# A change to a kernel

A Trainium2 kernel in raw Bass. Each change is traced through the code before it is run; then its result is given, and at the end why.

## The inputs

From the reference program:

~~~python
kernel_name = 'mk_hybrid_d1_jaxref_r4_5c9068'
~~~

The reference program's inputs, by name, type and shape:

~~~text
L0_attn_a_x: float32 [4, 1024, 256]
L0_attn_a_ln_gamma: float32 [256]
L0_attn_a_ln_beta: float32 [256]
L0_attn_a_w_qkv: float32 [256, 768]
L0_attn_a_b_qkv: float32 [768]
L0_attn_a_w_out: float32 [256, 256]
L0_attn_a_b_out: float32 [256]
L0_attn_b_Wk: float32 [64, 256]
L0_attn_b_Wv: float32 [64, 256]
L0_attn_b_Wq: float32 [64, 256]
L0_attn_b_Wo: float32 [256, 64]
L0_attn_b_ckw: float32 [64, 4]
L0_attn_b_ckb: float32 [64]
L0_attn_b_cvw: float32 [64, 4]
L0_attn_b_cvb: float32 [64]
L0_attn_b_cqw: float32 [64, 4]
L0_attn_b_cqb: float32 [64]
L0_attn_b_mW1: float32 [64, 64]
L0_attn_b_mW2: float32 [64, 64]
L0_attn_b_aW: float32 [64, 256]
L0_attn_b_ab: float32 [64]
L0_attn_b_eW: float32 [64, 256]
L0_attn_b_eb: float32 [64]
L0_attn_b_tW: float32 [64, 256]
L0_attn_b_tb: float32 [64]
L0_attn_b_norm_g: float32 [256]
L0_attn_b_gW: float32 [256, 256]
L0_attn_b_gb: float32 [256]
L0_ffn_weight: float32 [256, 256]
~~~

## The kernel

This version passes the check below. Parts that the changes do not touch are left out, as marked.

~~~python
from contextlib import ExitStack
import numpy as np
import concourse.bass as bass
from concourse import mybir
ALU = mybir.AluOpType
ACT = mybir.ActivationFunctionType
AX = mybir.AxisListType
F32 = mybir.dt.float32
F32R = mybir.dt.float32r
P = 128
B, T, C = 4, 1024, 256
TOK = B * T
H, HD = 16, 16
CH = C // P
CHUNK = 512
NCH = TOK // CHUNK
TPC = CHUNK // P
# ... lines 18 to 20 left out
class Steps:
    def __init__(self, eng, sem):
        self.eng, self.sem, self.base, self.k = eng, sem, 0, 0
    def at(self, base):
        self.base, self.k = base, 0
    def did(self, ins):
        self.k += 1
        ins.then_inc(self.sem, 1)
# ... lines 29 to 33 left out
NCOLS = 20
# ... lines 35 to 38 left out
def moments(dve, steps, src, stats, mv, ready, passed):
    n = src.shape[1]
    for i in range(n):
        steps.did(dve.bn_stats(stats[:, i, :], src[:, i, :]))
# ... lines 43 to 45 left out
        ins = dve.bn_aggr(mv[:, i, :], stats[:, i, :])
    ins.then_inc(ready, 1)
def normalise(dve, src, mv, rstd, dst, ready):
    n = src.shape[1]
    for i in range(n):
        ins = dve.tensor_scalar(dst[:, i, :], src[:, i, :], mv[:, i, 0:1], rstd[:, i:i + 1], ALU.subtract, ALU.mult)
# ... lines 52 to 59 left out
def inverse_deviation(pool, steps, var, const, tmp, rstd, ready):
    steps.did(pool.tensor_tensor(tmp, var, scalar(const, S_LN_EPS, tmp.shape), ALU.add))
# ... lines 62 to 64 left out
NG = B * H // GH
# ... lines 66 to 78 left out
def r32(ap):
    return ap.bitcast(F32R)
# ... lines 81 to 86 left out
def load_stacks(sp, qk_parts, stacks, g, slot):
    for qk, stack, part in ((0, stacks["q"], Q_PART), (1, stacks["k"], K_PART)):
        src = qk_parts[qk, bass.ds(g * CG, CG)].rearrange("(hp par d) a t -> par d a hp t", par=2, d=HD)
        for par, base in enumerate(BASES):
            for i in range(PAIRS):
                sp.dma_start(stack[slot][base + i * HD:base + (i + 1) * HD], src[par][:, part[i]]).then_inc(stacks["loaded"][slot], 16)
def project(nc, cols, rows, const, w, qk_parts, stacks, v_all, x_all, heads):
    with ExitStack() as ctx:
        def sb(name, shape, dt=F32):
            return ctx.enter_context(nc.sbuf_tensor("p1_" + name, shape, dt))
        sems = []
        ctx.callback(retire, nc, sems)
        def sem(name):
            sems.append(nc.alloc_semaphore("p1_" + name))
            return sems[-1]
        hT, hT_lo = sb("hT", [P, 2, CH, CHUNK]), [sb(f"hT_lo{i}", [P, CH, CHUNK]) for i in range(2)]
        wq = v_all[:, NG // 2:NG // 2 + 3].rearrange("p g k c -> p (g k c)").rearrange("p (g n) -> p g n", g=CH)
        h = [tile[:].rearrange("p a (b c) -> p (a b) c", c=C) for tile in heads["inverse"]]
        wq_hi, wq_lo = sb("wq_hi", [P, CH, 3 * C]), sb("wq_lo", [P, CH, 3 * C])
# ... lines 106 to 110 left out
        small, ones = sb("small", [P, 8]), sb("ones", [P, P])
        size, wt, beta = (v_all[:, i].rearrange("p (g k) c -> p g (k c)", g=CH) for i in range(NG - 3, NG))
        beta = beta[:, :, 0:P]
        ps_t = ctx.enter_context(nc.psum_tensor("ps_t", [P, CH, CHUNK], F32))
        ps_qk = ctx.enter_context(nc.psum_tensor("ps_qk", [P, 4, CHUNK], F32))
        ps_v = ctx.enter_context(nc.psum_tensor("ps_v", [P, 2, 2, C], F32))
# ... lines 117 to 131 left out
        def _(sp):
# ... lines 133 to 138 left out
            for n in range(NCH):
# ... lines 140 to 151 left out
                for j in range(4):
                    sp.wait_ge(lo_ready, 4 * n + j + 1)
                    dst = qk_parts[j // 2, C * b + P * (j % 2):C * b + P * (j % 2) + P, :, half * CHUNK:(half + 1) * CHUNK]
# ... lines 155 to 160 left out
        def _(pool):
# ... lines 162 to 164 left out
            for tile, value in ((ident[:], 0.0), (ones[:], 1.0), (ln_mul[:, 0:1], 1.0), (ln_mul[:, 1:2], 1.0 + LN_EPS),
                                (ln_add[:, 0:1], LN_EPS), (ln_add[:, 1:2], LN_EPS ** 2)):
                made.did(pool.memset(tile, value))
            for j, value in enumerate(SCALARS):
                made.did(pool.memset(const["scalars"][:, j:j + 1], value))
            made.settle()
            made.did(pool.affine_select(out=ident[:], in_=ident[:], compare_op=ALU.not_equal, fill=1.0, base=0,
                                        pattern=[[-1, P]], channel_multiplier=1))
            made.did(pool.memset(const["zeros"][:], 0.0))
            def deviation(n):
# ... lines 175 to 177 left out
                steps.did(pool.tensor_tensor(tmp[:, n], v, wide(ln_mul[:]), ALU.mult))
                steps.settle()
                steps.did(pool.tensor_tensor(tmp[:, n], tmp[:, n], wide(ln_add[:]), ALU.add))
# ... lines 181 to 184 left out
                steps.did(pool.tensor_tensor(tmp[:, n, 0], mv[:, n, :, 0], rstd[:, n, 0], ALU.mult))
                steps.settle()
                pool.tensor_tensor(shift[:, n], scalar(const, S_ZERO, [P, TPC]), tmp[:, n, 0], ALU.subtract).then_inc(sums_ready, 1)
# ... lines 188 to 190 left out
            for tile, value in ((const["minus_ident"], 0.0), (i2, 0.0), (const["mean"], 1.0 / HALF), (const["signed_mean"], 1.0 / HALF), (const["ab_init"], 0.0)):
                made.did(pool.memset(tile[:], value))
            made.settle()
            made.did(pool.affine_select(out=const["minus_ident"][:], in_=const["minus_ident"][:], compare_op=ALU.not_equal, fill=-1.0, base=0,
# ... lines 195 to 199 left out
            for lo in (0, HALF):
                part = slice(lo, lo + HALF)
                made.did(pool.affine_select(out=i2[part], in_=i2[part], compare_op=ALU.not_equal, fill=1.0, base=0,
                                            pattern=[[-1, HALF]], channel_multiplier=1))
                made.settle()
            made.did(pool.memset(const["ab_init"][LO], 1.0))
            made.did(pool.memset(const["signed_mean"][HI], -1.0 / HALF))
# ... lines 207 to 215 left out
        def _(dve):
            steps, ternary = Steps(dve, own), Steps(dve, ternary_steps)
# ... lines 218 to 225 left out
            def lower_weights():
                dve.wait_ge(vec_in, 16)
                dve.wait_ge(consts, 11)
                for c in range(CH):
                    dve.tensor_scalar(beta[:, c], ones[:], cols[:, COL_BETA + c:COL_BETA + c + 1], None, ALU.mult).then_inc(beta_ready, 1)
                for c in range(CH):
                    dve.wait_ge(whi_ready, c + 1)
                    dve.scalar_tensor_tensor(out=r32(wq_lo[:, c]), in0=wq[:, c], scalar=cols[:, COL_GAMMA + c:COL_GAMMA + c + 1],
                                             in1=wq_hi[:, c], op0=ALU.mult, op1=ALU.subtract).then_inc(wlo_ready, 1)
            def lower_rows(n):
                if n > 1:
                    dve.wait_ge(v_ready, 2 * (n - 1))
                for c in range(CH):
                    dve.wait_ge(hT_ready, CH * n + c + 1)
                    dve.tensor_tensor(r32(hT_lo[n % 2][:, c]), ps_t[:, c], hT[:, n % 2, c], ALU.subtract).then_inc(hTlo_ready, 1)
            def column_bias():
                dve.wait_ge(col_bias, 1)
                dve.tensor_tensor(cols[:, COL_BQK:COL_BQK + 4], cols[:, COL_BQK:COL_BQK + 4], ps_v[:, 0, 1, 0:4], ALU.add).then_inc(col_biased, 1)
# ... lines 244 to 248 left out
            def left(n, j):
                dve.wait_ge(hi_ready, 4 * n + j + 1)
                dve.scalar_tensor_tensor(out=r32(parts[:, n % 2, j, 1]), in0=ps_qk[:, j], scalar=cols[:, COL_BQK + j:COL_BQK + j + 1],
                                         in1=parts[:, n % 2, j, 0], op0=ALU.add, op1=ALU.subtract).then_inc(lo_ready, 1)
# ... lines 253 to 261 left out
            def ternary_weight():
                dve.wait_ge(total, 1)
                ternary.did(dve.tensor_scalar(small[:, 1:2], ps_v[:, 0, 0, 0:1], 1.0 / (C * C), 1e-5, ALU.mult, ALU.max))
                ternary.settle()
                dve.sem_inc(scale_taken, 1)
# ... lines 267 to 276 stand in the diff
            lower_weights()
            lower_rows(0)
            column_bias()
            norm(2)
            put_h(1)
            ternary_weight()
            ternary.settle()
# ... lines 284 to 297 left out
            ternary.settle()
        @block.scalar
        def _(act):
            act.dma_start(cols[:], w["cols"]).then_inc(vec_in, 16)
            act.dma_start(wt, w["w_ffn"].rearrange("(g p) n -> p g n", p=P)).then_inc(wt_in, 16)
            act.dma_start(wq, w["w_qkv"].rearrange("(g p) n -> p g n", p=P)).then_inc(wq_in, 16)
            act.dma_start(rows[:].rearrange("p a c -> p (a c)"), w["row_vectors"].to_broadcast([P, 4 * C])).then_inc(rows_in, 16)
            def turned(n):
# ... lines 306 to 308 left out
                for c in range(CH):
                    act.activation(r32(hT[:, n % 2, c]), ps_t[:, c], ACT.Copy).then_inc(hT_ready, 1)
            def plus_y(n):
                act.wait_ge(sums_ready, 2 * n + 2)
                act.wait_ge(h_ready, n + 1)
                for i in range(TPC):
                    at = x_all[:, TPC * n + i]
                    ins = act.activation(at, at, ACT.Identity, bias=shift[:, n, i:i + 1], scale=gain[:, n, i:i + 1])
                ins.then_inc(x_taken, 1)
            def splits(n):
                for j in range(4):
# ... lines 320 to 322 left out
                    act.activation(r32(parts[:, n % 2, j, 0]), ps_qk[:, j], ACT.Identity,
                                   bias=cols[:, COL_BQK + j:COL_BQK + j + 1]).then_inc(hi_ready, 1)
            act.wait_ge(wt_in, 16)
            act.activation(size, wt, ACT.Abs, accum_out=small[:, 0:1]).then_inc(row_sums, 1)
            act.wait_ge(vec_in, 16)
            act.wait_ge(wq_in, 16)
            for c in range(CH):
                act.activation(r32(wq_hi[:, c]), wq[:, c], ACT.Identity, scale=cols[:, COL_GAMMA + c:COL_GAMMA + c + 1]).then_inc(whi_ready, 1)
# ... lines 331 to 340 left out
        def _(pe):
            def transposes(n):
# ... lines 343 to 345 left out
                for c in range(CH):
                    for i in range(TPC):
                        ins = pe.transpose(ps_t[:, c, i * P:(i + 1) * P], h[n % 2][:, i, c * P:(c + 1) * P], const["ident"][:])
# ... lines 349 to 352 left out
            def queries_keys(n):
                pe.wait_ge(hT_ready, CH * (n + 1))
                for j in range(4):
                    if n:
                        pe.wait_ge(lo_ready, 4 * (n - 1) + j + 1)
                    for k, (wt_k, rows_k) in enumerate(parts_of(n)):
# ... lines 359 to 362 left out
                        for c in range(CH):
                            ins = pe.matmul(ps_qk[:, j], r32(wt_k[:, c, j * P:(j + 1) * P]), r32(rows_k[:, c]),
                                            start=k == 0 and c == 0, stop=k == 2 and c == CH - 1)
                    ins.then_inc(qk_ready, 1)
            def values(n):
                for i in range(TPC):
                    if n and i % 2 == 0:
                        pe.wait_ge(v_taken, 2 * (n - 1) + i // 2 + 1)
                    for k, (wt_k, rows_k) in enumerate(parts_of(n)):
                        for c in range(CH):
                            ins = pe.matmul(ps_v[:, i // 2, i % 2], r32(rows_k[:, c, i * P:(i + 1) * P]), r32(wt_k[:, c, 2 * C:]),
# ... lines 374 to 376 left out
            def biases():
# ... lines 378 to 383 left out
                for c in range(CH):
                    ins = pe.matmul(ps_v[:, 1, 1], beta[:, c], wq[:, c, 2 * C:], start=c == 0, stop=c == CH - 1)
# ... lines 386 to 388 left out
            pe.matmul(ps_v[:, 0, 0, 0:1], ones[:], small[:, 0:1], start=True, stop=True).then_inc(total, 1)
# ... lines 390 to 414 left out
def divide_heads(pool, heads, n):
    pool.wait_ge(heads["loaded"][n % 2], 16 * 2 * CH * (n // 2 + 1))
    o = heads["o"][n % 2]
    pool.tensor_tensor(o[:], o[:], heads["inverse"][n % 2][:], ALU.mult).then_inc(heads["divided"], 1)
def attend(nc, rows, const, x_all, qk_parts, stacks, v_all, oT, inverse, heads):
    with ExitStack() as ctx:
        def sb(name, shape, dt=F32):
            return ctx.enter_context(nc.sbuf_tensor(name, shape, dt))
        def sem(name):
            return ctx.enter_context(nc.semaphore("p2_" + name))
# ... lines 425 to 450 left out
        def _(sp):
            def place_max(g, slot, qc):
# ... lines 453 to 457 left out
                for par, base in enumerate(BASES):
# ... lines 459 to 496 left out
        def _(pool):
# ... lines 498 to 505 left out
            for n in range(NCH):
                at = x_all[:, TPC * n:TPC * n + TPC]
                pool.tensor_tensor(at, at, rows[:, ROW_BOUT:ROW_BOUT + 1].to_broadcast([P, TPC, C]), ALU.add).then_inc(bias_added, 1)
# ... lines 509 to 513 left out
            pool.tensor_tensor(const["w_gate"][:], const["w_gate"][:], norm_g.to_broadcast([P, CH, C]), ALU.mult).then_inc(bias_added, 1)
            pool.tensor_tensor(rows[:, ROW_GB:ROW_GB + 1], rows[:, ROW_GB:ROW_GB + 1], norm_g, ALU.mult).then_inc(bias_added, 1)
# ... lines 516 to 520 left out
        def _(act):
            act.sem_inc(exp_done, S_RING)
            def take_o(g, qc):
                act.wait_ge(pv_done, UNITS * g + KT * (qc + 1) + 2)
                act.wait_ge(o_out[qc], 16 * g)
                act.activation(o_sb[qc][:], ps_o[:], ACT.Copy).then_inc(o_taken, 1)
            def group(g, u, first=False):
                for qc in range(QC):
                    for kt in range(KT):
# ... lines 530 to 532 left out
                        for h in range(GH):
                            act.wait_ge(s_ready, GH * n + h + 1)
                            act.activation(prob[at % P_RING][:, h], ps_s[:, (GH * at + h) % S_RING],
                                           ACT.Exp, scale=HD ** -0.5).then_inc(exp_done, 1)
# ... lines 537 to 546 left out
        def _(dve):
            steps = Steps(dve, own)
            def maxima(g, qc):
# ... lines 550 to 556 left out
                steps.did(dve.tensor_tensor(maxm[:].rearrange("p (hp par t) -> p hp t par", hp=HP, par=2), by_head[:, :, :, 0], by_head[:, :, :, 1], ALU.max))
                steps.settle()
                steps.did(dve.tensor_scalar(r32(neg[:, 0]), maxm[:], -1.0, None, ALU.mult))
                steps.settle()
                steps.did(dve.scalar_tensor_tensor(out=neg[:, 1], in0=maxm[:], scalar=-1.0, in1=neg[:, 0],
# ... lines 562 to 579 left out
        def _(pe):
            pe.sem_inc(pv_done, 2)
            def score_for_max(g, slot, qc, i):
# ... lines 583 to 587 left out
                ins = pe.matmul(ps_m[:, i // 2 % M_PAIRS, i % 2], r32(q_st[slot][base:base + MROW, hp, q0:q0 + P]),
                          r32(k_st[slot][base:base + MROW, hp, kc * CHUNK:(kc + 1) * CHUNK]), start=True, stop=True)
                if i % 2:
                    ins.then_inc(m_ready, 1)
            def score(g, slot, qc, kt, h):
# ... lines 593 to 597 left out
                pe.matmul(ps_s[:, (GH * (UNITS * slot + KT * qc + kt) + h) % S_RING], r32(k_st[slot][rows, pair, kt * P:(kt + 1) * P]),
                          r32(q_st[slot][rows, pair, qc * CHUNK:(qc + 1) * CHUNK]), start=True, stop=True).then_inc(s_ready, 1)
# ... lines 600 to 613 left out
            def weigh_last(g, u, qc, kt, half, first):
                if kt:
                    weigh(g, u, qc, kt - 1, half)
                elif qc:
                    weigh(g, u, 0, KT - 1, half)
                elif not first:
# ... lines 620 to 652 left out
HALF = 64
LO, HI = slice(0, HALF), slice(HALF, P)
MC = 128
# ... lines 656 to 658 left out
def mix(nc, const, cols, oT, inverse, heads, x_all, gate_all, mem):
    with ExitStack() as ctx:
        def sb(name, shape, dt=F32):
            return ctx.enter_context(nc.sbuf_tensor("p3_" + name, shape, dt))
        def sem(name):
            return ctx.enter_context(nc.semaphore("p3_" + name))
        def two(name, shape):
            return [sb(f"{name}{s}", shape) for s in range(2)]
        w_out, w_t, w_p, w_gate = const["w_out"], const["ternary"], const["w_p"], const["w_gate"]
        o = heads["o"]
        hT, zT = two("hT", [P, CH, CHUNK]), two("zT", [P, CH, CHUNK])
        z, hid = sb("z", [P, TPC, C]), sb("hid", [P, TPC, C])
# ... lines 671 to 679 left out
        ab, C_, G, aqb = two("ab", [P, CHUNK]), two("C", [P, CHUNK]), two("G", [P, CHUNK]), two("aqb", [P, CHUNK])
        kce, vT, small = two("kce", [P, TPC, P]), two("vT", [P, TPC, HALF]), two("small", [P, TPC, 6])
        late, per_head = slice(B - 1, B), P // H
        late_sums = sb("late_sums", [P, T // per_head])
        ps_a = ctx.enter_context(nc.psum_tensor("p3_a", [P, 2, 2, C], F32))
        ps_t = ctx.enter_context(nc.psum_tensor("p3_t", [P, CH, CHUNK], F32))
# ... lines 686 to 688 left out
        var_z, rstd_z, z_ready, zT_turned, zT_ready = map(sem, ("var_z", "rstd_z", "z", "zT_in_psum", "zT"))
# ... lines 690 to 693 left out
        conv, kv_ready, kv_taken, kq_ready, g_ready = map(sem, ("convolved", "kvT_in_psum", "kT_and_vT", "kq_in_psum", "G"))
# ... lines 695 to 703 left out
        def valid(n):
            return 0 <= n < NCH
        block = ctx.enter_context(nc.Block())
        @block.sync
        def _(sp):
# ... lines 709 to 713 left out
            def store_scans(n):
# ... lines 715 to 717 left out
                sp.dma_start(mem["C"][:, at], C_[s][:]).then_inc(early_out[s], 16)
            def store_late(n):
                s, at, tiles = n % 2, slice(CHUNK * n, CHUNK * (n + 1)), slice(TPC * n, TPC * (n + 1))
                sp.wait_ge(g_ready, n + 1)
# ... lines 722 to 726 left out
                sp.dma_start(mem["small"][:, tiles], small[s][:]).then_inc(late_out[s], 16)
# ... lines 728 to 754 left out
        def _(pool):
            steps = Steps(pool, own_p)
            pool.memset(fz[LO], 0.0).then_inc(zeros_set, 1)
            for before, _, _, part in convolutions:
                pool.memset(before[0][part, 0:HALO], 0.0).then_inc(zeros_set, 1)
# ... lines 760 to 762 left out
            def memory_terms(n):
# ... lines 764 to 768 left out
                pool.tensor_tensor(aqb[s][:], ab[s][:], q_c[s][:], ALU.mult).then_inc(aqb_ready, 1)
                pool.wait_ge(kv_taken, n + 1)
                for j in range(2):
                    last = small[s][:, :, j:j + 1].to_broadcast([P, TPC, HALF])
                    ins = pool.tensor_tensor(kce[s][:, :, j * HALF:(j + 1) * HALF], kT[:], last, ALU.mult)
# ... lines 774 to 787 left out
        def _(act):
            def project_copies(n):
                s = n % 2
                theta_b = cols[HI, COL_THETA_B:COL_THETA_B + 1]
# ... lines 792 to 794 left out
                act.activation(pre[0][s][:, HALO:], ps_p[:, 0], ACT.Copy).then_inc(p_taken, 1)
# ... lines 796 to 800 left out
                act.activation(pre[1][s][LO, HALO:], ps_p[LO, 1], ACT.Copy).then_inc(p_taken, 1)
# ... lines 802 to 804 left out
                act.activation(sig_ea[:], ps_p[:, 2], ACT.Sigmoid, bias=cols[:, COL_GATE_B:COL_GATE_B + 1]).then_inc(p_taken, 1)
                act.wait_ge(sig_ready, 2 * n + 1)
                act.activation(sig_t[HI], sig_t[HI], ACT.Sigmoid).then_inc(sig_ready, 1)
            def oldest_taps(n):
                s = n % 2
                act.wait_ge(p_taken, 3 * n + 2)
                if s:
                    for before, _, _, part in convolutions:
                        act.activation(before[1][part, 0:HALO], before[0][part, CHUNK:], ACT.Copy).then_inc(halo_set, 1)
# ... lines 814 to 818 left out
                for before, after, col, part in convolutions:
                    act.activation(after[s][part], before[s][part, 0:CHUNK], ACT.Identity, bias=cols[part, col + 4:col + 5],
                                   scale=cols[part, col:col + 1]).then_inc(pre_ready, 1)
# ... lines 822 to 824 left out
            def means(n):
# ... lines 826 to 829 left out
                act.activation(eta[s][:], ps_p[:, 0], ACT.Copy, scale=0.9, bias=0.05).then_inc(gate_ready, 1)
                act.wait_ge(mean_ready, 2 * n + 2)
                act.activation(keep[s][:], ps_p[:, 1], ACT.Copy, scale=-0.1, bias=1.0).then_inc(gate_ready, 1)
            def theta(n):
# ... lines 834 to 836 left out
                act.activation(small[n % 2][:, :, SMALL_THETA], ps_p[:, 1, 0:TPC], ACT.Copy, scale=0.02).then_inc(th_taken, 1)
            def keys_values(n):
# ... lines 839 to 846 left out
                act.activation(vT[s][:], kv[:, 1], ACT.Copy)
                act.activation(kT[:], kv[:, 0], ACT.Copy).then_inc(kv_taken, 1)
                act.wait_ge(kv_taken, n + 1)
                for i in range(TPC):
                    act.activation(squares[:, i], kT[:, i], ACT.Square, scale=0.2,
                                   accum_out=small[s][:, i, SMALL_K2:SMALL_K2 + 1]).then_inc(k2_ready, 1)
            def take_gates(n):
                for k in range(2):
                    act.wait_ge(gates_ready, 2 * n + k + 1)
                    act.activation(gate_all[:, TPC * n + 2 * k:TPC * n + 2 * k + 2], ps_a[:, k], ACT.Copy).then_inc(gate_taken, 1)
            def copy_zT(n):
# ... lines 858 to 864 stand in the diff
                    act.wait_ge(gates_ready, 2 * (n - 2) + 2)
                act.activation(hT[n % 2][:], ps_t[:], ACT.Copy).then_inc(hT_ready, 1)
            act.wait_ge(zeros_set, 3)
            for it in ITERATIONS:
                if valid(it + 1):
# ... lines 870 to 885 left out
        def _(dve):
# ... lines 887 to 898 left out
            def add_ffn(n):
                dve.wait_ge(z_ready, n + 1)
                for k in range(2):
                    dve.wait_ge(f_ready, 2 * n + k + 1)
                    dve.tensor_tensor(x_of(n, 2 * k, 2 * k + 2), x_of(n, 2 * k, 2 * k + 2), ps_a[:, k], ALU.add).then_inc(x2_ready, 1)
                dve.wait_ge(x2_ready, 2 * n + 2)
                moments(dve, steps_h, x_of(n), stats[:, n % 2, 1], mv[:, n % 2, 1], var_h, passed)
# ... lines 906 to 910 left out
            def tap(n, j):
# ... lines 912 to 916 left out
                for before, after, col, part in convolutions:
                    ins = dve.scalar_tensor_tensor(out=after[s][part], in0=before[s][part, j:j + CHUNK], scalar=cols[part, col + j:col + j + 1],
                                                   in1=after[s][part], op0=ALU.mult, op1=ALU.add)
                    if j < HALO:
                        steps_c.did(ins)
                    else:
                        ins.then_inc(conv, 1)
            def scan_decays(n):
                s = n % 2
                dve.wait_ge(gate_ready, 2 * n + 2)
                for i in range(TPC):
                    c = slice(i * MC, (i + 1) * MC)
                    dve.tensor_tensor_scan(fz[HI, i], eta[s][HI, c], const["zeros"][HI], 1.0, ALU.mult, ALU.add)
                    ins = dve.tensor_tensor_scan(E[:, i], eta[s][:, c], const["minus_ident"][:], 0.0, ALU.mult, ALU.add)
                steps_s.did(ins)
            def scan_keeps(n):
# ... lines 933 to 938 left out
                for i in range(TPC):
                    c = slice(i * MC, (i + 1) * MC)
                    dve.tensor_tensor_scan(ab[s][:, c], keep[s][:, c], fz[:, i], const["ab_init"][:, 0:1], ALU.mult, ALU.add)
                    ins = dve.tensor_tensor_scan(C_[s][:, c], keep[s][:, c], E[:, i], 0.0, ALU.mult, ALU.add)
                steps_s.did(ins)
# ... lines 944 to 946 left out
                dve.tensor_copy(small[s][:, :, 0:1], c_v[:, :, MC - 1:])
                dve.tensor_copy(small[s][:, :, 1:2], E[:, :, MC - 1:])
                dve.tensor_copy(small[s][:, :, 2:3], ab_v[:, :, MC - 1:])
                dve.tensor_copy(small[s][:, :, 3:4], fz[:, :, MC - 1:]).then_inc(scanned, 1)
            def products_of_keys(n):
                s = n % 2
                dve.wait_ge(kq_ready, n + 1)
                dve.tensor_tensor(G[s][:], ps_p[:, 2], C_[s][:], ALU.mult).then_inc(g_ready, 1)
            dve.wait_ge(zeros_set, 3)
            for it in ITERATIONS:
# ... lines 957 to 968 left out
                if valid(it + 2):
                    add_ffn(it + 2)
# ... lines 971 to 977 left out
            dve.wait_ge(g_ready, NCH)
        @block.tensor
        def _(pe):
# ... lines 981 to 986 left out
            def turn(src, done):
                for c in range(CH):
                    for i in range(TPC):
                        ins = pe.transpose(ps_t[:, c, i * P:(i + 1) * P], src[:, i, c * P:(c + 1) * P], ident[:])
                ins.then_inc(done, 1)
            def out_products(n):
                pe.wait_ge(heads["divided"], n + 1)
                for k in range(2):
                    if valid(n - 3):
                        pe.wait_ge(gate_taken, 2 * (n - 3) + k + 1)
                    elif valid(n - 2):
                        pe.wait_ge(x2_ready, 2 * (n - 2) + k + 1)
                    elif n:
                        pe.wait_ge(x1_ready, 2 * (n - 1) + k + 1)
                    token_products(k, o[n % 2], w_out, w_ready)
            def ffn_products(n):
                pe.wait_ge(zT_ready, n + 1)
                for k in range(2):
# ... lines 1005 to 1008 left out
                    token_products(k, zT[n % 2], w_t, f_ready)
# ... lines 1010 to 1016 left out
            def turn_z(n):
# ... lines 1018 to 1020 left out
                elif n:
                    pe.wait_ge(zT_ready, n)
                turn(z, zT_turned)
            def turn_h(n):
                pe.wait_ge(h_ready, n + 1)
                if valid(n + 1):
                    pe.wait_ge(zT_ready, n + 2)
                else:
                    pe.wait_ge(hT_ready, n)
                turn(hid, hT_turned)
            def projections(n):
                pe.wait_ge(hT_ready, n + 1)
                for j in range(3):
# ... lines 1034 to 1037 left out
                    if n > 1 and j == 2:
                        pe.wait_ge(g_ready, n - 1)
# ... lines 1040 to 1042 left out
            def gate_means(n):
                pe.wait_ge(p_taken, 3 * n + 3)
                for j, part in enumerate((LO, HI)):
                    pe.matmul(ps_p[:, j], const["mean"][part], sig_ea[part], start=True, stop=True).then_inc(mean_ready, 1)
            def key_products(n):
# ... lines 1048 to 1054 left out
                if n:
                    pe.wait_ge(g_ready, n)
# ... lines 1057 to 1060 left out
            def theta(n):
                pe.wait_ge(ln_ready, n + 1)
                pe.wait_ge(gate_ready, 2 * n + 2)
                for i in range(TPC):
                    c = slice(i * P, (i + 1) * P)
                    ins = pe.matmul(ps_p[:, 1, i:i + 1], sig_t[:, c], const["signed_mean"][:], start=True, stop=True)
# ... lines 1067 to 1085 left out
def remember(nc, const, rows, w, mem, x_all, gate_all, out):
    with ExitStack() as ctx:
        def sb(name, shape, dt=F32):
            return ctx.enter_context(nc.sbuf_tensor("p4_" + name, shape, dt))
        def sem(name):
            return ctx.enter_context(nc.semaphore("p4_" + name))
        def two(name, shape):
            return [sb(f"{name}{s}", shape) for s in range(2)]
        kF, vF, vT, kce, small = two("kF", [P, B, MC]), two("vF", [P, B, MC]), two("vT", [P, B, HALF]), two("kce", [P, B, P]), two("small", [P, B, 6])
        aqb, G, C_, ab = two("aqb", [P, B, MC]), two("G", [P, B, MC]), two("C", [P, B, MC]), two("ab", [P, B, MC])
        ws1, ws2 = two("ws1", [P, B, P]), two("ws2", [P, B, P])
        aF, g1, g2 = two("aF", [P, B, MC]), two("g1", [P, B, 2, HALF]), two("g2", [P, B, 2, HALF])
        w_o, w_t = const["w_o"], const["ternary"]
        sgF, sgT, aT, ds, u = sb("sgF", [P, B, MC]), sb("sgT", [P, B, HALF]), sb("aT", [P, B, HALF]), sb("ds", [P, B, HALF]), sb("u", [P, B, HALF])
        w2 = sb("w2", [P, B, HALF])
        ace, mixer = sb("ace", [P, B, 2, HALF]), sb("mixer", [P, B, 2, HALF])
        eF, eT, dz = sb("eF", [P, B, MC]), sb("eT", [P, B, HALF]), sb("dz", [P, B, HALF])
# ... lines 1103 to 1109 stand in the diff
        stats, mv, rstd, tmp = sb("stats", [P, B, 6]), sb("mv", [P, B, 2]), sb("rstd", [P, B]), sb("tmp", [P, B])
        bank = [ctx.enter_context(nc.psum_tensor(f"p4_bank{i}", [P, CHUNK], F32)) for i in range(4)]
        ps_o = ctx.enter_context(nc.psum_tensor("p4_o", [P, 2, 2, C], F32))
        ps_g = ctx.enter_context(nc.psum_tensor("p4_g", [P, 2, CHUNK], F32))
        NEAR = slice(0, B * HALF)
        def cols(b, n):
            return slice(b * n, (b + 1) * n)
# ... lines 1117 to 1122 left out
        squares_a, squares_e, norm_ready, pow_ready, g_ready, st_ready, ws_ready = map(sem, (
            "a_norms", "e_norms", "gradient_norms", "inverse_norms", "gradients", "states_in_psum", "states"))
        z2_ready, sg2_ready, h_ready, ah_ready, G2_ready, hab_ready, r_ready, rF_ready = map(sem, (
            "z2_in_psum", "sigmoid_2", "h", "ah_in_psum", "G2", "h_scaled", "r_in_psum", "rF"))
# ... lines 1127 to 1132 stand in the diff
        out_c = out.rearrange("(b c p) n -> c p b n", b=B, p=P)
        x_c, gate_c = ([a[:].rearrange("p (b c) n -> p c b n", b=B)[:, c] for c in range(NM)] for a in (x_all, gate_all))
        def valid(c):
            return 0 <= c < NM
# ... lines 1137 to 1144 left out
        def _(sp):
            def load_chain(c):
# ... lines 1147 to 1150 left out
                for dst, src in ((kF[s][LO], kv[LO]), (vF[s][HI], kv[HI]), (vT[s][:], terms("vT", c)), (kce[s][:], terms("kce", c)), (small[s][:], terms("small", c))):
                    sp.dma_start(dst, src).then_inc(chain_in[s], 16)
            def load_out(c):
# ... lines 1154 to 1156 left out
                for dst, name in ((aqb, "aqb"), (G, "G"), (C_, "C"), (ab, "ab")):
# ... lines 1158 to 1174 left out
        def _(pe):
# ... lines 1176 to 1180 left out
            def c1(c):
# ... lines 1182 to 1186 left out
                each(lambda b: pe.matmul(bank[0][LO, cols(b, MC)], ws1[s][:, b, 0:HALF], kF[s][:, b], start=True, stop=True), z_ready)
                each(lambda b: pe.matmul(bank[1][:, cols(b, HALF)], kF[s][:, b], ws1[s][:, b, 0:HALF], start=True, stop=True), z_ready)
                if c:
                    pe.wait_ge(ws_ready, 2 * c)
                each(lambda b: pe.transpose(bank[2][:, cols(b, HALF)], ws2[s][LO, b], ident[LO, 0:HALF]), z_ready)
            def c2(c):
                s = c % 2
                pe.wait_ge(aF_ready, c + 1)
                each(lambda b: pe.matmul(bank[0][HI, cols(b, MC)], ws2[s][:, b, 0:HALF], aF[s][:, b], start=True, stop=True), p_ready)
                pe.wait_ge(sg_ready, 3 * c + 3)
                each(lambda b: pe.matmul(bank[2][:, cols(b, HALF)], aF[s][:, b], ws2[s][:, b, 0:HALF], start=True, stop=True), p_ready)
            def c3(c):
                pe.wait_ge(aT_ready, c + 1)
                pe.wait_ge(e_ready, 2 * c + 1)
                each(lambda b: pe.matmul(bank[1][:, cols(b, HALF)], eF[:, b], w2[:, b], start=True, stop=True), da_ready)
            def c4(c):
                s = c % 2
                pe.wait_ge(lhs_ready, c + 1)
                for j, (lhs, grad, state) in enumerate(((kce[s], g1[s], ws1[s]), (ace, g2[s], ws2[s]))):
                    pe.wait_ge(g_ready, 2 * c + j + 1)
                    for b in range(B):
                        o_b = bank[2 * j][:, cols(b, P)]
# ... lines 1209 to 1212 left out
            def o1(c):
# ... lines 1214 to 1216 left out
                pe.wait_ge(g_ready, 2 * c + 2)
                for b in range(B):
                    o_b = bank[3][:, cols(b, MC)]
# ... lines 1220 to 1222 left out
            def o2(c):
                pe.wait_ge(h_ready, c + 1)
                each(lambda b: pe.matmul(bank[3][:, cols(b, MC)], aF[c % 2][:, b], h[:, b], start=True, stop=True), ah_ready)
            def o3(c):
# ... lines 1227 to 1229 left out
                for b in range(B):
                    o_b = bank[3][LO, cols(b, MC)]
# ... lines 1232 to 1234 left out
            def o4(c):
                pe.wait_ge(rF_ready, c + 1)
                pe.wait_ge(gated, c)
                each(lambda b: pe.matmul(ps_o[:, b // 2, b % 2], rF[:, b], w_o[:], start=True, stop=True), o_ready)
            def turn(c):
                pe.wait_ge(zn_ready, c + 1)
                pe.wait_ge(x4_ready, 2 * c)
                for g in range(CH):
                    for b in range(B):
                        ins = pe.transpose(ps_g[:, g, cols(b, P)], z[:, b, g * P:(g + 1) * P], ident[:])
# ... lines 1245 to 1253 stand in the diff
            pe.wait_ge(set0, 10)
            c1(0)
            for c in STEPS:
                if valid(c - 1):
# ... lines 1258 to 1277 stand in the diff
            def c1(c):
                act.wait_ge(z_ready, 3 * c + 1)
                act.activation(sgF[LO], split(bank[0][LO]), ACT.Sigmoid).then_inc(sg_ready, 1)
                act.wait_ge(z_ready, 3 * c + 2)
                act.activation(sgT[:], split(bank[1][:, NEAR]), ACT.Sigmoid).then_inc(sg_ready, 1)
                act.wait_ge(z_ready, 3 * c + 3)
                act.activation(w2[HI], split(bank[2][HI, NEAR]), ACT.Copy).then_inc(sg_ready, 1)
# ... lines 1285 to 1288 left out
            def c4(c):
                for j, state in enumerate((ws1, ws2)):
                    act.wait_ge(st_ready, 2 * c + j + 1)
                    act.activation(state[1 - c % 2][:], split(bank[2 * j][:]), ACT.Copy).then_inc(ws_ready, 1)
# ... lines 1293 to 1295 left out
            def r_out(c):
                act.wait_ge(r_ready, c + 1)
                act.activation(rF[LO], split(bank[3][LO]), ACT.Copy).then_inc(rF_ready, 1)
            def mean_squares(c):
                act.wait_ge(o_ready, c + 1)
                if c:
                    act.wait_ge(ms_ready, B * c)
                for b in range(B):
                    act.activation(junk[:, b], ps_o[:, b // 2, b % 2], ACT.Square, scale=C ** -0.5,
# ... lines 1305 to 1315 stand in the diff
                    squares(eT, 1, e_ready, 2 * c + 2, squares_e)
                if valid(c - 3):
                    copy_zT(c - 3)
                if valid(c - 1):
# ... lines 1320 to 1327 stand in the diff
            def wide(ap):
                return ap.to_broadcast([P, B, HALF])
            def slope(c):
                pool.wait_ge(sg_ready, 3 * c + 2)
                pool.tensor_tensor(u[:], sgT[:], scalar(const, S_ONE, u.shape), ALU.subtract).then_inc(own_a, 1)
                pool.wait_ge(own_a, 2 * c + 1)
                pool.wait_ge(aT_ready, c + 1)
                pool.tensor_tensor(u[:], u[:], aT[:], ALU.mult).then_inc(own_a, 1)
# ... lines 1336 to 1338 left out
                pool.tensor_tensor(ds[:], sgT[:], u[:], ALU.subtract).then_inc(slope_ready, 1)
            def left_sides(c):
# ... lines 1341 to 1345 left out
                for j in range(2):
                    pool.tensor_tensor(mixer[:, :, j], ident2, wide(small[s][:, :, 2 + j:3 + j]), ALU.mult)
                for j in range(2):
                    ins = pool.tensor_tensor(ace[:, :, j], aT[:], wide(small[s][:, :, j:j + 1]), ALU.mult)
                ins.then_inc(lhs_ready, 1)
            def power(src, dst, done):
                pool.tensor_tensor(dst, src, scalar(const, S_MINUS_HALF, [P, B]), ALU.pow).then_inc(done, 1)
            def scale_h(c):
                pool.wait_ge(h_ready, c + 1)
                if c:
# ... lines 1356 to 1363 stand in the diff
                power(norms[:, 4], norms[:, 5], pow_ready)
            def inverse_rms(c):
                pool.wait_ge(ms_ready, B * (c + 1))
                if c:
                    pool.wait_ge(gated, c)
                pool.tensor_tensor(ms[:, 1], ms[:, 0], scalar(const, S_RMS_EPS, [P, B]), ALU.add).then_inc(own_p, 1)
                pool.wait_ge(own_p, c + 1)
                power(ms[:, 1], ms[:, 2], rms_ready)
            def deviation(c):
                pool.wait_ge(var_ready, c + 1)
                variance_steps.at(c)
                inverse_deviation(pool, variance_steps, mv[:, :, 1], const, tmp[:], rstd[:], rstd_ready)
            variance_steps = Steps(pool, own_v)
# ... lines 1377 to 1388 stand in the diff
                    inverse_norms(c)
                if valid(c - 1):
                    bias_gate(c - 1)
        @block.vector
        def _(dve):
# ... lines 1394 to 1396 left out
            def c1(c):
                dve.wait_ge(sg_ready, 3 * c + 1)
                dve.tensor_tensor(aF[c % 2][LO], split(bank[0][LO]), sgF[LO], ALU.mult).then_inc(aF_ready, 1)
# ... lines 1400 to 1403 left out
                dve.tensor_tensor(aT[:], split(bank[1][:, NEAR]), sgT[:], ALU.mult).then_inc(aT_ready, 1)
            def c2(c):
                dve.wait_ge(p_ready, 2 * c + 1)
                dve.tensor_tensor(eF[HI], split(bank[0][HI]), vF[c % 2][HI], ALU.subtract).then_inc(e_ready, 1)
                dve.wait_ge(p_ready, 2 * c + 2)
# ... lines 1409 to 1414 stand in the diff
                dve.wait_ge(squares_a, B * (c + 1))
                dve.wait_ge(squares_e, B * (c + 1))
                norm_steps.did(dve.scalar_tensor_tensor(out=norms[:, 2], in0=norms[:, 0], scalar=0.04, in1=norms[:, 1], op0=ALU.mult, op1=ALU.mult))
                dve.wait_ge(da_ready, c + 1)
                dve.wait_ge(slope_ready, c + 1)
                dve.tensor_tensor(dz[:], split(bank[1][:, NEAR]), ds[:], ALU.mult).then_inc(da_taken, 1)
                dve.wait_ge(da_taken, c + 1)
                norm_steps.settle()
                for b in range(B):
                    norm_steps.did(dve.tensor_tensor_reduce(sq[:, b], dz[:, b], dz[:, b], small[s][:, b, SMALL_K2:SMALL_K2 + 1], norms[:, 2, b:b + 1],
# ... lines 1425 to 1430 stand in the diff
                for src, dst in ((dz, g1), (eT, g2)):
                    dve.tensor_tensor(dst[s][:], src[:].unsqueeze(2).to_broadcast([P, B, 2, HALF]),
                                      factor[:].unsqueeze(2).unsqueeze(3).to_broadcast([P, B, 2, HALF]), ALU.mult).then_inc(g_ready, 1)
            def o1(c):
# ... lines 1435 to 1437 left out
                dve.tensor_tensor(h[:], split(bank[3][:]), sg2[:], ALU.mult).then_inc(h_ready, 1)
            def o2(c):
                dve.wait_ge(ah_ready, c + 1)
                dve.tensor_tensor(G2[:], split(bank[3][:]), C_[c % 2][:], ALU.mult).then_inc(G2_ready, 1)
            def add_output(c):
# ... lines 1443 to 1445 left out
                for b in range(B):
                    ins = dve.scalar_tensor_tensor(out=gate_c[c][:, b], in0=ps_o[:, b // 2, b % 2], scalar=ms[:, 2, b:b + 1], in1=gate_c[c][:, b],
                                                   op0=ALU.mult, op1=ALU.mult)
                ins.then_inc(gated, 1)
                dve.wait_ge(gated, c + 1)
                dve.tensor_tensor(x_c[c], x_c[c], gate_c[c], ALU.add).then_inc(y_ready, 1)
            def statistics(c):
                stat_steps.at(B * c)
                dve.wait_ge(y_ready, c + 1)
# ... lines 1455 to 1462 left out
            def add_ffn(c):
                for k in range(2):
                    dve.wait_ge(f_ready, 2 * c + k + 1)
                    x_k = x_c[c][:, 2 * k:2 * k + 2]
                    dve.tensor_tensor(x_k, x_k, ps_g[:, k].rearrange("p (a n) -> p a n", a=2), ALU.add).then_inc(x4_ready, 1)
            for c in STEPS:
# ... lines 1469 to 1473 left out
                    o1(c - 1)
                if valid(c):
                    c2(c)
                if valid(c - 1):
# ... lines 1478 to 1488 stand in the diff
        def sb(name, shape, dt=F32):
            return ctx.enter_context(nc.sbuf_tensor(name, shape, dt))
        def dram(name, shape, dt=F32):
            return nc.dram_tensor(name, shape, dt).ap()
# ... lines 1493 to 1499 stand in the diff
        heads = {"o": [sb(f"heads{i}", [P, CH, CHUNK]) for i in range(2)], "inverse": [sb(f"inverse{i}", [P, CH, CHUNK]) for i in range(2)],
                 "loaded": [ctx.enter_context(nc.semaphore(f"heads{i}_loaded")) for i in range(2)],
                 "divided": ctx.enter_context(nc.semaphore("heads_divided"))}
        with ExitStack() as attention:
            v_all = attention.enter_context(nc.sbuf_tensor("v_all", [P, NG, KT, CG], F32))
            stacks = {k: [attention.enter_context(nc.sbuf_tensor(f"{k}_stack{i}", [P, HP, T], F32)) for i in range(SLOTS)] for k in "qk"}
            stacks["loaded"] = [attention.enter_context(nc.semaphore(f"stack{i}_loaded")) for i in range(SLOTS)]
            project(nc, cols, rows, const, t, qk_parts, stacks, v_all, x_all, heads)
            attend(nc, rows, const, x_all, qk_parts, stacks, v_all, oT, inverse, heads)
        mem = {"kv": dram("m_kv", (P, TOK)), "aqb": dram("m_aqb", (P, TOK)), "C": dram("m_C", (P, TOK)), "G": dram("m_G", (P, TOK)),
               "ab": dram("m_ab", (P, TOK)), "kce": dram("m_kce", (P, NT, P)), "vT": dram("m_vT", (P, NT, HALF)), "small": dram("m_small", (P, NT, 6))}
        gate_all = sb("gate_all", [P, NT, C])
        mix(nc, const, cols, oT, inverse, heads, x_all, gate_all, mem)
        remember(nc, const, rows, t, mem, x_all, gate_all, out.rearrange("b t c -> (b t) c"))
_OUTS = [((B, T, C), "float32")]
def lay_out(inp):
    attn = lambda n: inp["L0_attn_a_" + n]
    memo = lambda n: inp["L0_attn_b_" + n]
    a = {"x": attn("x").reshape(TOK, C), "w_qkv": attn("w_qkv"), "w_out": attn("w_out"),
         "w_ffn": inp["L0_ffn_weight"].T, "w_gate": memo("gW").T, "w_o": memo("Wo").T, "m1T": memo("mW1").T, "m2T": memo("mW2").T,
         "w_p": np.concatenate([memo(n) for n in ("Wk", "Wv", "Wq", "tW", "eW", "aW")]).T}
    cols = np.zeros((P, NCOLS), np.float32)
    for v, at in ((attn("ln_gamma"), COL_GAMMA), (attn("ln_beta"), COL_BETA), (attn("b_qkv")[:2 * C], COL_BQK)):
        cols[:, at:at + v.size // P] = v.reshape(-1, P).T
    for part, at, n in ((LO, COL_KV, "ck"), (HI, COL_KV, "cv"), (LO, COL_Q, "cq")):
        cols[part, at:at + 4] = memo(n + "w")
        cols[part, at + 4] = memo(n + "b")
    for part, at, n in ((LO, COL_GATE_B, "eb"), (HI, COL_GATE_B, "ab"), (HI, COL_THETA_B, "tb")):
        cols[part, at] = memo(n)
    a["cols"] = cols
    a["row_vectors"] = np.concatenate([attn("b_qkv")[2 * C:], attn("b_out"), memo("norm_g"), memo("gb")]).reshape(1, 4 * C)
# ... lines 1531 to 1546 left out
~~~

## The check

Each version is built for the chip and then run in the instruction-level simulator with its race detector on. The run must end, and the outputs must be finite and agree with the reference within bounds. A version can fail by a data race, a semaphore race, a deadlock, NaN or inf, wrong values, a read of memory that it has not written, or a refusal by the build. The simulator fills memory that was never written with NaN and refuses most reads of bytes that still belong to an earlier tile. The race detector takes semaphore waits and drains, with what follows from them, as order. Queue order serves between TensorE's matmuls and transposes, except in the row-tile case below; on another engine it does not order a compute instruction's write after an earlier compute instruction's read, whatever the distance. It also counts as data races, when nothing orders them, two engines on one PSUM bank and 32-partition quadrant, reads included; two matmuls from different row tiles of one tiling mode into one bank and quadrant; and two Pool instructions in which different Q7 cores both read or both write the same 16 partitions, the cores being counted from each operand's start partition. A wait on an engine's compute instruction covers its earlier compute instructions. Most reads of SBUF or PSUM bytes last written under another tensor's name are refused, padding included.

## Change 1, to the kernel above

~~~diff
--- before.py
+++ after.py
@@ -267,10 +267,11 @@
                 ternary.did(dve.tensor_scalar(small[:, 2:3], small[:, 1:2], 0.5, None, ALU.mult))
                 ternary.did(dve.tensor_scalar(small[:, 3:4], small[:, 1:2], -0.5, None, ALU.mult))
                 ternary.settle()
-                ternary.did(dve.tensor_scalar(size, wt, small[:, 2:3], small[:, 1:2], ALU.is_gt, ALU.mult))
-                ternary.did(dve.tensor_scalar(const["ternary"][:], wt, small[:, 3:4], small[:, 1:2], ALU.is_lt, ALU.mult))
+                ternary.did(dve.tensor_scalar(const["ternary_scale"][:], small[:, 1:2], 1.0, None, ALU.mult))
+                ternary.did(dve.tensor_scalar(size, wt, small[:, 2:3], None, ALU.is_gt))
+                ternary.did(dve.tensor_scalar(r32(const["ternary"][:]), wt, small[:, 3:4], None, ALU.is_lt))
                 ternary.settle()
-                ternary.did(dve.tensor_tensor(const["ternary"][:], size, const["ternary"][:], ALU.subtract))
+                ternary.did(dve.tensor_tensor(r32(const["ternary"][:]), size, const["ternary"][:], ALU.subtract))
             norm(0)
             norm(1)
             put_h(0)
@@ -858,7 +859,7 @@
                 act.wait_ge(zT_turned, n + 1)
                 if n > 1:
                     act.wait_ge(f_ready, 2 * (n - 2) + 2)
-                act.activation(zT[n % 2][:], ps_t[:], ACT.Copy).then_inc(zT_ready, 1)
+                act.activation(zT[n % 2][:], ps_t[:], ACT.Identity, scale=const["ternary_scale"][:]).then_inc(zT_ready, 1)
             def copy_hT(n):
                 act.wait_ge(hT_turned, n + 1)
                 if n > 1:
@@ -1103,7 +1104,7 @@
         sq, sq_act = sb("sq", [P, B, HALF]), sb("sq_act", [P, 2, B, HALF])
         norms = sb("norms", [P, 6, B])
         sg2, h, hab, G2, rF = sb("sg2", [P, B, MC]), sb("h", [P, B, MC]), sb("hab", [P, B, MC]), sb("G2", [P, B, MC]), sb("rF", [P, B, MC])
-        z, zT = sb("z", [P, B, C]), sb("zT", [P, CH, B * P])
+        z, zT, zT_lo = sb("z", [P, B, C]), sb("zT", [P, CH, B * P]), sb("zT_lo", [P, CH, B * P])
         factor = sb("factor", [P, B])
         junk = sb("junk", [P, B, C])
         ms = sb("ms", [P, 3, B])
@@ -1127,6 +1128,7 @@
         o_ready, ms_ready, rms_ready, gated, y_ready = map(sem, ("out_in_psum", "mean_squares", "inverse_rms", "gated", "y"))
         var_ready, rstd_ready, zn_ready, zT_turned, zT_ready, f_ready, x4_ready, x4_out = map(sem, (
             "variance", "rstd", "z", "zT_in_psum", "zT", "ffn_in_psum", "x4", "x4_stored"))
+        zTlo_ready = sem("zT_lo")
         da_taken, passed, gate_ready = sem("da_taken"), sem("passed"), sem("gate_biased")
         NORM_STEPS, WEIGHTS = B + 2, 16 * 2
         own_n, own_s, own_p, own_v, own_a = map(sem, ("norm_steps", "stats_steps", "mean_square_steps", "variance_steps", "slope_steps"))
@@ -1245,9 +1247,12 @@
                 ins.then_inc(zT_turned, 1)
             def ffn(c):
                 pe.wait_ge(zT_ready, c + 1)
+                pe.wait_ge(zTlo_ready, c + 1)
                 for b in range(B):
-                    for g in range(CH):
-                        ins = pe.matmul(ps_g[:, b // 2, cols(b % 2, C)], zT[:, g, cols(b, P)], w_t[:, g], start=g == 0, stop=g == CH - 1)
+                    for k, part in enumerate((zT, zT_lo)):
+                        for g in range(CH):
+                            ins = pe.matmul(ps_g[:, b // 2, cols(b % 2, C)], r32(part[:, g, cols(b, P)]), r32(w_t[:, g]),
+                                            start=k == 0 and g == 0, stop=k == 1 and g == CH - 1)
                     if b % 2:
                         ins.then_inc(f_ready, 1)
             pe.wait_ge(w_in, WEIGHTS)
@@ -1258,20 +1263,22 @@
                     o1(c - 1)
                 if valid(c):
                     c2(c)
-                if valid(c - 3):
-                    turn(c - 3)
                 if valid(c - 1):
                     o2(c - 1)
                 if valid(c):
                     c3(c)
                 if valid(c - 3):
-                    ffn(c - 3)
+                    turn(c - 3)
                 if valid(c - 1):
                     o3(c - 1)
+                if valid(c - 1) and not valid(c):
+                    o4(c - 1)
+                if valid(c - 3):
+                    ffn(c - 3)
                 if valid(c + 1):
                     c4(c)
                     c1(c + 1)
-                if valid(c - 1):
+                if valid(c - 1) and valid(c):
                     o4(c - 1)
         @block.scalar
         def _(act):
@@ -1305,11 +1312,13 @@
                                    accum_out=ms[:, 0, b:b + 1]).then_inc(ms_ready, 1)
             def copy_zT(c):
                 act.wait_ge(zT_turned, c + 1)
-                act.activation(zT[:], ps_g[:], ACT.Copy).then_inc(zT_ready, 1)
+                act.activation(r32(zT[:]), ps_g[:], ACT.Identity, scale=const["ternary_scale"][:]).then_inc(zT_ready, 1)
             for c in STEPS:
                 if valid(c):
                     c1(c)
                     squares(aT, 0, aT_ready, c + 1, squares_a)
+                if valid(c - 2):
+                    mean_squares(c - 2)
                 if valid(c - 1):
                     sigmoid2(c - 1)
                 if valid(c):
@@ -1320,8 +1329,6 @@
                     r_out(c - 1)
                 if valid(c + 1):
                     c4(c)
-                if valid(c - 1):
-                    mean_squares(c - 1)
             act.wait_ge(ws_ready, 2 * (NM - 1))
         @block.gpsimd
         def _(pool):
@@ -1356,8 +1363,8 @@
                     pool.wait_ge(r_ready, c)
                 pool.tensor_tensor(hab[:], h[:], ab[c % 2][:], ALU.mult).then_inc(hab_ready, 1)
             def bias_gate(c):
-                if c > 1:
-                    pool.wait_ge(y_ready, c - 1)
+                if valid(c + 1):
+                    pool.wait_ge(g_ready, 2 * (c + 1) + 2)
                 pool.tensor_tensor(gate_c[c], gate_c[c], rows[:, ROW_GB:ROW_GB + 1].to_broadcast([P, B, C]), ALU.add).then_inc(gate_ready, 1)
             def inverse_norms(c):
                 pool.wait_ge(norm_ready, c + 1)
@@ -1377,12 +1384,12 @@
             for c in STEPS:
                 if valid(c - 3):
                     deviation(c - 3)
-                if valid(c - 2):
-                    inverse_rms(c - 2)
                 if valid(c):
                     slope(c)
                 if valid(c + 1) and valid(c):
                     left_sides(c)
+                if valid(c - 2):
+                    inverse_rms(c - 2)
                 if valid(c - 1):
                     scale_h(c - 1)
                 if valid(c):
@@ -1409,6 +1416,10 @@
                 if c:
                     dve.wait_ge(squares_e, B * c)
                 dve.tensor_tensor(eT[:], split(bank[2][:, NEAR]), vT[c % 2][:], ALU.subtract).then_inc(e_ready, 1)
+            def lower_zT(c):
+                dve.wait_ge(zT_ready, c + 1)
+                dve.scalar_tensor_tensor(out=r32(zT_lo[:]), in0=ps_g[:], scalar=const["ternary_scale"][:], in1=zT[:],
+                                         op0=ALU.mult, op1=ALU.subtract).then_inc(zTlo_ready, 1)
             def c3(c):
                 s = c % 2
                 norm_steps.at(NORM_STEPS * c)
@@ -1425,6 +1436,8 @@
                                                             ALU.mult, ALU.add, norms[:, 3, b:b + 1]))
                 norm_steps.settle()
                 dve.tensor_scalar(norms[:, 4], norms[:, 3], RMS_EPS ** 2, None, ALU.max).then_inc(norm_ready, 1)
+                if valid(c - 3):
+                    lower_zT(c - 3)
                 dve.wait_ge(pow_ready, c + 1)
                 norm_steps.did(dve.scalar_tensor_tensor(out=factor[:], in0=norms[:, 5], scalar=1.0, in1=small[s][:, :, SMALL_THETA], op0=ALU.min, op1=ALU.mult))
                 norm_steps.settle()
@@ -1478,11 +1491,15 @@
                     o2(c - 1)
                 if valid(c):
                     c3(c)
-                if valid(c - 3):
-                    add_ffn(c - 3)
+                    if valid(c - 3):
+                        add_ffn(c - 3)
+                elif valid(c - 3):
+                    lower_zT(c - 3)
                 if valid(c - 2):
                     add_output(c - 2)
                     statistics(c - 2)
+                if not valid(c) and valid(c - 3):
+                    add_ffn(c - 3)
 _INS = ["x", "w_qkv", "cols", "row_vectors", "w_ffn", "w_out", "w_p", "w_gate", "w_o", "m1T", "m2T"]
 def build(nc, t, out):
     with ExitStack() as ctx:
@@ -1493,7 +1510,7 @@
         cols, rows, x_all = sb("cols", [P, NCOLS]), sb("rows", [P, 4, C]), sb("x_all", [P, NT, C])
         const = {"ident": sb("ident", [P, P]), "minus_ident": sb("minus_ident", [P, P]), "ident2": sb("ident2", [P, HALF]),
                  "zeros": sb("zeros", [P, MC]), "mean": sb("mean", [P, P]), "scalars": sb("scalars", [P, len(SCALARS)]),
-                 "ab_init": sb("ab_init", [P, 1]), "signed_mean": sb("signed_mean", [P, 1]), "ternary": sb("ternary", [P, CH, C]),
+                 "ab_init": sb("ab_init", [P, 1]), "signed_mean": sb("signed_mean", [P, 1]), "ternary": sb("ternary", [P, CH, C]), "ternary_scale": sb("ternary_scale", [P, 1]),
                  "w_out": sb("w_out", [P, CH, C]), "w_p": sb("w_p", [P, CH, 3 * P]), "w_gate": sb("w_gate", [P, CH, C]), "w_o": sb("w_o", [P, C])}
         qk_parts = dram("qk_parts", (2, B * C, PARTS, T))
         oT, inverse = dram("oT", (NG * P, T)), dram("inverse_sums", (B * H, T))
~~~

### Trace

**Step 1, inventory.**
- Ternary weight: a new `const["ternary_scale"]` [P,1] takes `small[:, 1:2]`. The two comparisons lose their multiply, and `ternary` is written through `r32`. There is one more `ternary.did`.
- Mix `copy_zT`: Identity with pointer scale `ternary_scale`.
- Remember: new `zT_lo` [P,2,512] and new semaphore `zTlo_ready`. `ffn` becomes four float32r matmuls per b into `ps_g`.
- PE order: `turn` moves after `c3`, and `ffn` after `o3`. `o4` precedes `ffn` only when c = NM.
- ACT: `copy_zT` is scaled and rounded. `mean_squares` moves from step c (for c-1) to the next step, as `mean_squares(c - 2)`.
- Pool: the wait in `bias_gate` changes, and `inverse_rms` moves behind `left_sides`.
- DVE: `lower_zT` is new, inside `c3` or alone in the drain; `add_ffn` is reordered.

**Step 2, the ternary arithmetic.** Is the product unchanged? `size` is 1 where w > 0.5s, and `ternary` is 1 where w < -0.5s. Their difference is +1, 0 or -1, exact in any rounded form. The scale s is moved to zT in both consumers: mix through `scale=const["ternary_scale"][:]`, remember through `copy_zT` and `lower_zT`. Every printed use of `w_t` multiplies one of those. No factor is lost or doubled.

**Step 3, ordering of the new DVE writes.** `small[:, 1:2]` is settled before `ternary_scale` reads it. The in-place subtract follows `ternary.settle()`, which counts the extra `did` by itself. A wait on `ternary_steps` with a fixed number would lie in omitted lines. `ternary_scale` is first read two phases later, and the final printed `ternary.settle()` covers its write. It is written under its own name on all 128 partitions.

**Step 4, operand legality.** `lower_zT` has in0 = `ps_g[:]`, [P,2,512] in PSUM, in1 = `zT[:]`, [P,2,512] in SBUF, and a [P,1] fp32 SBUF scalar. The Trainium skill allows VectorE only one PSUM tensor input, and there is one. The matmul operands are `r32(zT)`, `r32(zT_lo)` and `r32(w_t)`, each last written through `r32`. Output is 256 fp32 columns, inside one 2 KiB bank. The groups for b=0 and b=1 share a bank, but b=0 stops before b=1 starts, so b=1 clearing the has_written bits harms nothing. The high part is rounded(p·s), the low part is p·s minus it; against weights of ±1 the sum keeps precision.

**Step 5, space.** `zT_lo` adds 4096 bytes per partition. Printed persistent tiles, with `gate_all` and `heads`, come to about 98.6 KB, and the phase's printed tiles to about 96.6 KB. That is near 195,200 bytes against about 208 KiB, more than 5 KiB clear. Earlier phases grow by a tiny tile only.

**Step 6, `ps_g`, `zT` and `zT_lo`.** Take chunk 0 at c=3. `turn(0)` writes both banks and raises `zT_turned` to 1. ACT reads, writes zT and raises `zT_ready` to 1. DVE passes `dve.wait_ge(zT_ready, c + 1)`, so its read of `ps_g` cannot meet ACT's. PE `ffn(0)` waits for both semaphores before overwriting `ps_g`. At c=4, `turn(1)` waits `x4_ready` 2, reached after `add_ffn(0)` has read both halves. ACT's rewrite of zT follows `zT_turned` 2, hence x4 2, hence `f_ready` 2, hence all `ffn(0)` reads. DVE's rewrite of `zT_lo` follows its own earlier wait on `f_ready` 2. All reuse is ordered.

**Step 7, does delaying `mean_squares` free a buffer too early?** At step c, `r_out(c - 1)` rewrites `rF[LO]`, last read by `o4(c - 2)`. ACT has already run `mean_squares(c - 2)` in that same step, whose `act.wait_ge(o_ready, c + 1)` demands o_ready = c-1, the completion of that `o4`. For `ps_o`, `o4(c-1)` waits `gated` >= c-1, meaning the products of `add_output(c-2)` that read `ps_o` are finished, which follow the reciprocal rms and thus ACT's reads. The same chain protects `ms[:, 0]`.

**Step 8, the Pool move.** `inverse_rms` formerly came ahead of `slope`; could its wait have protected `u`, `ace` or `mixer`? `slope(c)` waits `sg_ready` 3c+2, from ACT after PE `c1(c)`, queued after `c4(c-1)`. That one waited `g_ready` 2c, and DVE produced it after consuming `slope_ready`. So the previous reads of `u`, `ace` and `mixer` are complete. The omitted lines in `left_sides` are not needed for this. Its own `own_p` count still rises by one per chunk.

**Step 9, `bias_gate`.** With eight chunks, at step 1 `bias_gate(0)` waits 2·1+2 = 4, given by DVE `c3(1)`. `inverse_norms(1)` stands before it on Pool, so `pow_ready` is not held back. At step 7 `bias_gate(6)` waits 16, the last value g_ready reaches. `bias_gate(7)` has no wait. The dropped `y_ready` wait guarded another chunk's `gate_c`; the slice written here is disjoint. `add_output(c-2)` needs the gate from the previous Pool step, so no loop arises.

**Step 10, cycle hunt, middle step c=4.** DVE in `c3(4)` raises `norm_ready` and then waits for zT of chunk 1. ACT reaches `copy_zT(1)` after `mean_squares(2)` and the squares. `mean_squares(2)` needs `o4(2)`, last on PE in step 3, needing `gated` 2 from `add_output(1)`, DVE step 3. PE reaches `turn(1)` after `c3(4)`, whose inputs precede DVE's `c3`. PE `ffn(1)` waits for `lower_zT(1)`, already issued before DVE's `add_ffn(1)`. `o3(3)` needs Pool `scale_h(3)`, behind `inverse_rms(2)`, which needs only `mean_squares(2)`. No edge points back.

**Step 11, the drain.** At c=8, DVE runs `lower_zT(5)`, `add_output(6)`, statistics, `add_ffn(5)`. PE runs `turn(5)`, `o3(7)`, `o4(7)`, `ffn(5)`. `o4(7)` waits gated 7 from `add_output(6)`, which stands before `add_ffn(5)` on DVE. `add_output(6)` needs Pool `inverse_rms(6)` and ACT `mean_squares(6)`, fed by `o4(6)` at step 7. At c=9 `mean_squares(7)` finds `o4(7)` done; at c=10 only chunk 7's ffn work remains. For c=0 to 2 neither variant of `lower_zT` runs, matching PE.

**Step 12, `z` rewrite after the later `turn`.** The place of normalise is omitted. DVE waits on chunk c-3's zT before leaving step c in both branches, so a later normalise would follow that transpose; a wait inside SP's loads stays unseen.

**Forecast.** No fault was found. The riskiest access is DVE's read of `ps_g` between ACT's copy and PE's overwrite. It is closed by `dve.wait_ge(zT_ready, c + 1)` and `pe.wait_ge(zTlo_ready, c + 1)`. The residue is a hidden wait depending on the old order. A pass is expected.

Verdict before the run: it passes the check (chance of passing: 84 in 100).

### Result

The version passed the check. It also gave the right result on a Trainium2 chip.

## Why change 1 passed

A near version deadlocked:

~~~text
DeadlockException: Deadlock detected!
simulate(): machine quiescent with 25 timeline(s) still parked — deadlock:
  Core 0: DVE waits for PE, PE waits for DVE.
  Core 0: DVE is stuck at I-15502 (TensorTensor, kernel.py:1480): p4_ffn_in_psum (Sem216) is 8 and must be >= 9. PE I-14454 (Matmult, kernel.py:1254) would add 1, but comes 12 instructions after I-14441, where PE is stuck; 7 more instructions would add to it.
  Core 0: PE is stuck at I-14441 (Matmult, kernel.py:1240): p4_gated (Sem209) is 5 and must be >= 6. DVE I-15510 (TensorScalarPtr, kernel.py:1
~~~

From that version to this one:

~~~diff
--- before.py
+++ after.py
@@ -1272,5 +1272,5 @@
                 if valid(c - 1):
                     o3(c - 1)
-                if valid(c - 1) and not valid(c + 1):
+                if valid(c - 1) and not valid(c):
                     o4(c - 1)
                 if valid(c - 3):
@@ -1279,5 +1279,5 @@
                     c4(c)
                     c1(c + 1)
-                if valid(c - 1) and valid(c + 1):
+                if valid(c - 1) and valid(c):
                     o4(c - 1)
         @block.scalar
~~~

The fragile place is the last step with a live chain, c = 7 of 0 to 7. There DVE runs `c3(7)`, then `add_ffn(4)`, and only then `add_output(5)`. `add_ffn(4)` waits for `f_ready` 2·4+1 = 9, which PE's `ffn(4)` supplies. `o4(6)` waits `pe.wait_ge(gated, c)`, that is 6, and the sixth increment comes from `add_output(5)`. So on PE `ffn(4)` must stand before `o4(6)`.

The near version hoists `o4` under `not valid(c + 1)`, which is already true at c = 7. `o4(6)` then blocks `ffn(4)`. The message shows this: `p4_ffn_in_psum` is 8 and needs 9, its matmult 12 instructions behind the stuck PE, while `p4_gated` is 5 and needs 6.

This version tests `not valid(c)`, so step 7 keeps `ffn(4)` first through `if valid(c - 1) and valid(c):`. The hoist fires only at c = 8, where DVE has also swapped: `add_output(6)` gives `gated` 7 for `o4(7)` before `add_ffn(5)` waits. The rule, that PE must not hoist `o4` at a step where DVE still runs `add_ffn` before `add_output`, comes from the code; the message confirms the cycle.

The trace in hindsight. The forecast was right. Step 11 came nearest: it paired PE's hoisted `o4(7)` with `add_output(6)` standing before `add_ffn(5)` at c = 8. One clause is inexact: step 10 says `inverse_rms(2)` needs only `mean_squares(2)`, but it also waits for `gated` 2, which `o4(2)` had already required, so the conclusion stands. Step 10 traced c = 4 but never set `o4(3)` and `add_output(2)` against `ffn(1)` and `add_ffn(1)`, and c = 7, the boundary where the near version stuck, was not walked. Step 5's estimate recounts to 195,420 bytes for the printed tiles, `scalars` excluded, still clear of the limit. Step 12 rested on left-out lines about the rewrite of `z`; the pass shows no fault there in the simulator. The chip result supports this version's output.

To carry over. When a software pipeline's drain reorders work on two engines under validity tests, walk the last live step and the first drain step on both queues, and check that neither engine switches at a step where the other's order still holds back what it waits for.
